# A change to a kernel

A Trainium2 kernel in Tile for eight cores. Each change is traced through the code before it is run; then its result is given, and at the end why.

## The inputs

From the reference program:

~~~python
kernel_name = 'mk_sandwich_d1_jaxref_r8_5de0bf'
~~~

The reference program's inputs, by name, type and shape, before any split over the cores:

~~~text
L0_attn_x: bfloat16 [4, 1024, 128]
L0_attn_ln_g: bfloat16 [128]
L0_attn_ln_b: bfloat16 [128]
L0_attn_wq: bfloat16 [128, 1024]
L0_attn_bq: bfloat16 [1024]
L0_attn_wk: bfloat16 [128, 1024]
L0_attn_bk: bfloat16 [1024]
L0_attn_wv: bfloat16 [128, 1024]
L0_attn_bv: bfloat16 [1024]
L0_attn_w0: bfloat16 [1024, 128]
L0_attn_b0: bfloat16 [128]
L0_ffn_router_w: bfloat16 [8, 128]
L0_ffn_lora_down: bfloat16 [8, 16, 128]
L0_ffn_lora_up: bfloat16 [8, 128, 16]
~~~

## The kernel

This version passes the check below. Lines that stand in the diff are not repeated here, as marked.

~~~python
import concourse.bass as bass
import concourse.tile as tile
from concourse import mybir
from concourse.dve_ops import TENSOR_TENSOR_REDUCE_ADD_MIN
from concourse.kernels.custom_comms.operand import get_peer_info
from concourse.libnrt import PhysicalAddress
from concourse.replica_groups import logical_to_physical_core_id
BF = mybir.dt.bfloat16
F32 = mybir.dt.float32
U32 = mybir.dt.uint32
ALU = mybir.AluOpType
ACT = mybir.ActivationFunctionType
X = mybir.AxisListType.X
ET = mybir.EngineType
GROUPS = [list(range(8))]
# ... lines 16 to 22 stand in the diff
        "L0_attn_wq": (None, "hbm"),
        "L0_attn_wk": (None, "hbm"),
        "L0_attn_wv": (None, "hbm"),
        "L0_attn_bq": ("hbm",),
        "L0_attn_bk": ("hbm",),
    }
def _peer(arm, rank):
    phys = logical_to_physical_core_id(arm.logical - arm.logical % 8 + rank, arm.node_id_4)
    info = get_peer_info(arm.pa, PhysicalAddress.from_phys(phys, node_id=arm.node_id_4))
    return info.peer_pid, info.peer_routing_id, info.peer_dma_mask
def _engines_between(arm, src, dst):
    base = arm.logical - arm.logical % 8
# ... lines 35 to 45 stand in the diff
    es = contextlib.ExitStack()
    with es:
        cp = es.enter_context(tc.sbuf_pool(name="const", bufs=1))
        wp = es.enter_context(tc.sbuf_pool(name="work", bufs=2))
        jp = es.enter_context(tc.sbuf_pool(name="junkp", bufs=4))
        ptp = es.enter_context(tc.sbuf_pool(name="pt", bufs=6))
        ps_s = es.enter_context(tc.psum_pool(name="ps_s", bufs=4))
# ... lines 53 to 59 stand in the diff
        weffr = cp.tile([128, 2, 128], BF, name="weffr")
        x_sb = cp.tile([128, NB, 128], BF, name="x_sb")
        xv = x_d[0].rearrange("(t p) e -> p t e", p=128)
        wq = cp.tile([128, 512], BF, name="wq")
        wk = cp.tile([128, 512], BF, name="wk")
        wv = cp.tile([128, 512], BF, name="wv")
        small = cp.tile([128, 18], BF, name="small")
        w0 = cp.tile([128, 8, 128], BF, name="w0")
        b0b = cp.tile([128, 128], BF, name="b0b")
        x_own = cp.tile([128, 4, 128], BF, name="x_own")
        rw = cp.tile([8, 128], BF, name="rw")
# ... lines 71 to 85 stand in the diff
        emask = cp.tile([128, 8], F32, name="emask")
        epst = cp.tile([128, 2], F32, name="epst")
        kb = cp.tile([128, 4, 1024], BF, name="kb")
        qT = cp.tile([128, 4, 1024], BF, name="qT")
        kT = cp.tile([128, 4, 1024], BF, name="kT")
        qa = cp.tile([128, 4, 1024], BF, name="qa")
        ka = cp.tile([128, 4, 1024], BF, name="ka")
        va = cp.tile([128, NB, 8, 65], BF, name="va")
        smallf = cp.tile([128, 10], F32, name="smallf")
        ONES = 0x3F803F80
        nc.vector.memset(ident[:], 0.0)
        nc.vector.memset(epst[:, 0:1], EPS)
        nc.vector.memset(epst[:, 1:2], EPS * EPS)
        mhalf = cp.tile([128, 4], F32, name="mhalf")
        nc.vector.memset(mhalf[:], -0.5)
        nc.vector.memset(mask[:], 0.0)
        nc.vector.memset(maskT[:], 0.0)
        nc.gpsimd.affine_select(out=ident[:], in_=ident[:], compare_op=ALU.not_equal, fill=1.0,
                                base=0, pattern=[[-1, 128]], channel_multiplier=1)
        nc.gpsimd.affine_select(out=mask[:, 0:128], in_=mask[:, 0:128], compare_op=ALU.is_ge, fill=-1e30,
                                base=0, pattern=[[1, 128]], channel_multiplier=-1)
# ... lines 107 to 114 stand in the diff
        nc.gpsimd.memset(emask[:], 1.0)
        nc.gpsimd.affine_select(out=emask[:], in_=emask[:], compare_op=ALU.is_ge, fill=0.0,
                                base=0, pattern=[[-16, 8]], channel_multiplier=1)
        nc.gpsimd.affine_select(out=emask[:], in_=emask[:], compare_op=ALU.is_ge, fill=0.0,
                                base=15, pattern=[[16, 8]], channel_multiplier=-1)
        mv = cp.tile([128, NB, 2], F32, name="mv")
        lnv = cp.tile([128, NB], F32, name="lnv")
        rs = cp.tile([128, NB], F32, name="rs")
        zn = cp.tile([128, NB, 128], BF, name="zn")
        xnT = cp.tile([128, NB * 128], BF, name="xnT")
        xhb = cp.tile([128, 4, 128], F32, name="xhb")
        mvo = cp.tile([128, 4, 2], F32, name="mvo")
        own = cp.tile([128, 4, 128], F32, name="own")
        w0o = cp.tile([128, 4, 128], BF, name="w0o")
        weff = cp.tile([128, 128], BF, name="weff")
        rwT = cp.tile([128, 8], BF, name="rwT")
        luT = cp.tile([128, 128], BF, name="luT")
        coll = es.enter_context(tc.collective(replica_groups=GROUPS, sems=9,
                                              shared_outs=[r[:] for r in rcv] + [g[:] for g in gb] + [weffr[:]]))
        es.enter_context(tc.manual_schedule(engines={ET.PE, ET.Activation, ET.DVE}))
        def ln_stats(hh):
            ts = range(hh * 4, hh * 4 + 4)
            sts = []
            for t in ts:
                st = wp.tile([128, 6], F32, name="st", bufs=4)
                nc.vector.bn_stats(out=st[:], in_=x_sb[:, t])
                sts.append(st)
            for t, st in zip(ts, sts):
                nc.vector.bn_aggr(out=mv[:, t], in_=st[:])
            tsl = slice(hh * 4, hh * 4 + 4)
            nc.scalar.activation(out=lnv[:, tsl], in_=mv[:, tsl, 1], func=ACT.Ln, bias=epst[:, 1:2], scale=1.0 + EPS)
            nc.scalar.activation(out=rs[:, tsl], in_=lnv[:, tsl], func=ACT.Exp, scale=-0.5)
        def ln_apply(hh):
            pT = ps_m.tile([128, 4, 128], BF, name="pT", tag="m")
            for t in range(hh * 4, hh * 4 + 4):
                nc.vector.tensor_scalar(out=zn[:, t], in0=x_sb[:, t], scalar1=mv[:, t, 0:1], scalar2=rs[:, t:t + 1],
                                        op0=ALU.subtract, op1=ALU.mult)
# ... lines 152 to 191 stand in the diff
                junk = jp.tile([128, 512], BF, name="junk")
# ... lines 193 to 259 stand in the diff
            hov = ho[i][:, g * 256:(g + 1) * 256].rearrange("p (h d) -> p h d", h=4)
            rz = wp.tile([128, 4], F32, name="rz")
            if i == ORDER[-1]:
# ... lines 263 to 360 stand in the diff
                    n = sum(_engines_between(arm, s, 0) for s in range(1, 8))
                    coll.wait_inc(coll.sems[4 + t], n, acquire=[gb[t][:, 1:8]])
                else:
                    p = _peer(arm, 0)
                    coll.remote_dma(gb[t][:, r], gb[t][:, 0], remote_sem=coll.sems[4 + t], pid=p[0], routing_id=p[1],
                                    dma_engine_mask=p[2])
            state.setdefault("stored", []).append(t)
        def store(t):
            ov = out_d[:, :, :].rearrange("b (t h p) e -> t h p b e", h=2, p=128)[t]
            for arm in tc.SwitchCoreId([ET.SP], n=128):
                if arm.logical % 8 == 0:
                    for h in range(2):
                        nc.sync.dma_start(out=ov[h], in_=gb[t][:].rearrange("p (b h) e -> h p b e", h=2)[h])
        def prep_late():
# ... lines 375 to 394 stand in the diff
            bias = cp.tile([128, 128], F32, name="bias")
            nc.vector.tensor_tensor(out=bias[:], in0=pb[:], in1=b0b[:], op=ALU.add)
            for s in (3, 0, 1, 2):
# ... lines 398 to 404 stand in the diff
            nc.vector.tensor_copy(out=rwT[:], in_=prw[:, 0:8])
            nc.vector.tensor_copy(out=luT[:], in_=prw[:, 8:136])
# ... lines 407 to 413 stand in the diff
            nc.vector.tensor_copy(out=lg[:], in_=plg[:])
            top = cp.tile([128, 8], F32, name="top")
            nc.vector.max(out=top[:], in_=lg[:])
            neg = cp.tile([128, 1], F32, name="neg")
# ... lines 418 to 440 stand in the diff
            nc.gpsimd.tensor_copy(out=weffr[:, 0], in_=weffs[:])
            for arm in tc.SwitchCoreId([ET.Pool], n=128):
                p = _peer(arm, (arm.logical % 8) ^ 1)
# ... lines 444 to 505 stand in the diff
~~~

## The check

Each version is built for the chip and then run in the instruction-level simulator with its race detector on. The run must end, and the outputs must be finite and agree with the reference within bounds. A version can fail by a data race, a semaphore race, a deadlock, NaN or inf, wrong values, a read of memory that it has not written, or a refusal by the build. The simulator fills memory that was never written with NaN and refuses most reads of bytes that still belong to an earlier tile. Tile gives a tile its slot at its first write; tiles of one tag take their slots in the order in which the code first writes them, while other ready work may be reordered; a deadlock over slots is found when the kernel is built. The race detector takes semaphore waits and drains, with what follows from them, as order. Queue order serves between TensorE's matmuls and transposes, except in the row-tile case below; on another engine it does not order a compute instruction's write after an earlier compute instruction's read, whatever the distance. It also counts as data races, when nothing orders them, two engines on one PSUM bank and 32-partition quadrant, reads included; two matmuls from different row tiles of one tiling mode into one bank and quadrant; and two Pool instructions in which different Q7 cores both read or both write the same 16 partitions, the cores being counted from each operand's start partition. A wait on an engine's compute instruction covers its earlier compute instructions. Most reads of SBUF or PSUM bytes last written under another tensor's name are refused, padding included.

## Change 1, to the kernel above

~~~diff
--- before.py
+++ after.py
@@ -16,7 +16,6 @@
 EPS = 1e-5
 NB = 8
 ORDER = (7, 6, 0, 1, 2, 3, 4, 5)
-LEAD = 0.85
 def input_shard_spec():
     return {
         "L0_attn_x": (("core_a", "core_b"), None, None),
@@ -35,11 +34,22 @@
     a, b = (PhysicalAddress.from_phys(logical_to_physical_core_id(base + r, arm.node_id_4), node_id=arm.node_id_4)
             for r in (src, dst))
     return bin(get_peer_info(a, b).peer_dma_mask).count("1")
+class Clock:
+    def __init__(self):
+        self.pe = self.dve = self.act = self.pool = 0.0
+        self.s = [0.0] * 4
+        self.si = 0
+        self.tp = [0.0] * 2
+        self.ti = 0
+        self.o = 0.0
+    def on(self, eng, ns, after=0.0):
+        t = max(getattr(self, eng), self.pe, after) + ns
+        setattr(self, eng, t)
+        return t
 def kernel(tc, ins, outs):
     nc = tc.nc
     x_d, out_d = ins["L0_attn_x"], outs[0]
-    pid = nc.partition_id()
-    half = nc.snap(pid % 2)
+    half_v = nc.vector.snap(nc.vector.partition_id() % 2)
     def col(d):
         return d[:].rearrange("(c p) -> p c", p=128)
     import contextlib
@@ -53,7 +63,7 @@
         ps_t = es.enter_context(tc.psum_pool(name="ps_t", bufs=2))
         ps_o = es.enter_context(tc.psum_pool(name="ps_o", bufs=1))
         ps_m = es.enter_context(tc.psum_pool(name="ps_m", bufs=1))
-        snd = [cp.tile([128, 128], BF, name=f"snd{t}") for t in range(4)]
+        snd = [cp.tile([128, 2, 128], BF, name=f"snd{t}") for t in range(4)]
         rcv = [cp.tile([128, 128], BF, name=f"rcv{t}") for t in range(4)]
         gb = [cp.tile([128, 8, 128], BF, name=f"gb{t}") for t in range(4)]
         weffs = cp.tile([128, 128], BF, name="weffs")
@@ -71,15 +81,15 @@
         ld = cp.tile([128, 128], BF, name="ld")
         lu = cp.tile([128, 8, 16], BF, name="lu")
         nc.sync.dma_start(out=x_sb[:, 4:8], in_=xv[:, 4:8])
-        nc.scalar.dma_start(out=small[:, 0:1], in_=col(ins["L0_attn_ln_g"]))
-        nc.scalar.dma_start(out=small[:, 1:2], in_=col(ins["L0_attn_ln_b"]))
-        nc.scalar.dma_start(out=x_sb[:, 0:4], in_=xv[:, 0:4])
+        nc.gpsimd.dma_start(out=small[:, 0:1], in_=col(ins["L0_attn_ln_g"]))
+        nc.gpsimd.dma_start(out=small[:, 1:2], in_=col(ins["L0_attn_ln_b"]))
+        nc.gpsimd.dma_start(out=small[:, 2:6], in_=col(ins["L0_attn_bq"]))
+        nc.gpsimd.dma_start(out=small[:, 6:10], in_=col(ins["L0_attn_bk"]))
+        nc.scalar.preload_act_table_set("natural_log_exp_and_others")
         nc.sync.dma_start(out=wq[:], in_=ins["L0_attn_wq"][:, :])
         nc.sync.dma_start(out=wk[:], in_=ins["L0_attn_wk"][:, :])
-        nc.scalar.dma_start(out=small[:, 2:6], in_=col(ins["L0_attn_bq"]))
-        nc.scalar.dma_start(out=small[:, 6:10], in_=col(ins["L0_attn_bk"]))
+        nc.sync.dma_start(out=x_sb[:, 0:4], in_=xv[:, 0:4])
         nc.sync.dma_start(out=wv[:], in_=ins["L0_attn_wv"][:, :])
-        nc.scalar.preload_act_table_set("natural_log_exp_and_others")
         ident = cp.tile([128, 128], BF, name="ident")
         mask = cp.tile([128, 1024], BF, name="mask")
         maskT = cp.tile([128, 128], BF, name="maskT")
@@ -107,8 +117,8 @@
         nc.gpsimd.affine_select(out=maskT[:], in_=maskT[:], compare_op=ALU.is_ge, fill=-1e30,
                                 base=0, pattern=[[-1, 128]], channel_multiplier=1)
         nc.gpsimd.tensor_copy(out=smallf[:, 0:2], in_=small[:, 0:2])
+        nc.gpsimd.tensor_copy(out=smallf[:, 2:10], in_=small[:, 2:10])
         nc.gpsimd.memset(kb[0:64].rearrange("p c n -> p (c n)").bitcast(U32), 0)
-        nc.gpsimd.tensor_copy(out=smallf[:, 2:10], in_=small[:, 2:10])
         nc.gpsimd.memset(kb[0:1].rearrange("p c n -> p (c n)").bitcast(U32), ONES)
         nc.gpsimd.memset(ka[64:65].rearrange("p c n -> p (c n)").bitcast(U32), ONES)
         nc.gpsimd.memset(va[:, :, :, 64:65], 1.0)
@@ -152,40 +162,65 @@
                 nc.tensor.transpose(pT[:, t - hh * 4], zn[:, t], ident[:])
             nc.scalar.activation(out=xnT[:, hh * 512:(hh + 1) * 512], in_=pT[:].rearrange("p t e -> p (t e)"),
                                  func=ACT.Identity, scale=smallf[:, 0:1], bias=smallf[:, 1:2])
-        def evac(on_act, out, in_, bias):
-            if on_act:
+        m = Clock()
+        done = set()
+        def less_busy():
+            return "act" if m.act <= m.dve + 100 else "dve"
+        def evac(eng, out, in_, bias):
+            if eng == "act":
                 nc.scalar.activation(out=out, in_=in_, func=ACT.Identity, bias=bias)
             else:
                 nc.vector.tensor_scalar(out=out, in0=in_, scalar1=bias, scalar2=None, op0=ALU.add)
-        def proj_qk(c, n, q_act, k_act):
+        def proj_qk(c, n):
             sl = slice(n * 512, (n + 1) * 512)
-            p = ps_s.tile([128, 512], F32, name="pq", tag="s")
-            nc.tensor.matmul(p[:], lhsT=wq[:, c * 128:(c + 1) * 128], rhs=xnT[:, sl], start=True, stop=True)
-            evac(q_act, qT[:, c, sl], p[:], smallf[:, 2 + c:3 + c])
-            p2 = ps_s.tile([128, 512], F32, name="pk", tag="s")
-            nc.tensor.matmul(p2[:], lhsT=wk[:, c * 128:(c + 1) * 128], rhs=xnT[:, sl], start=True, stop=True)
-            evac(k_act, kT[:, c, sl], p2[:], smallf[:, 6 + c:7 + c])
-            nc.sync.dma_start(out=qa[0:64, c, sl], in_=qT[0:64, c, sl])
-            nc.sync.dma_start(out=ka[0:64, c, sl], in_=kT[0:64, c, sl])
-            nc.sync.dma_start(out=kb[64:128, c, sl], in_=kT[64:128, c, sl])
+            for w, dst, b in ((wq, qT, 2), (wk, kT, 6)):
+                p = ps_s.tile([128, 512], F32, name="pqk", tag="s")
+                nc.tensor.matmul(p[:], lhsT=w[:, c * 128:(c + 1) * 128], rhs=xnT[:, sl], start=True, stop=True)
+                m.pe = max(m.pe, m.s[m.si]) + 266
+                eng = less_busy()
+                evac(eng, dst[:, c, sl], p[:], smallf[:, b + c:b + 1 + c])
+                m.s[m.si] = m.on(eng, 571 if eng == "act" else 658)
+                m.si = (m.si + 1) % 4
+            if c % 2:
+                cs = slice(c - 1, c + 1)
+                nc.sync.dma_start(out=ka[0:64, cs, sl], in_=kT[0:64, cs, sl])
+                nc.sync.dma_start(out=kb[64:128, cs, sl], in_=kT[64:128, cs, sl])
+                nc.sync.dma_start(out=qa[0:64, cs, sl], in_=qT[0:64, cs, sl])
+                for i in range(n * 4, n * 4 + 4):
+                    ready[i, c // 2] = max(m.act, m.dve) + 3500
+            done.add(("qk", c, n))
         def proj_v(j):
             p = ps_t.tile([128, 512], F32, name="pv", tag="tp")
             nc.tensor.matmul(p[:], lhsT=xnT[:, j * 128:(j + 1) * 128], rhs=wv[:], start=True, stop=True)
-            nc.scalar.copy(out=va[:, j, :, 0:64], in_=p[:].rearrange("p (h d) -> p h d", h=8))
+            m.pe = max(m.pe, m.tp[m.ti]) + 266
+            eng = less_busy()
+            (nc.scalar.copy if eng == "act" else nc.vector.tensor_copy)(
+                out=va[:, j, :, 0:64], in_=p[:].rearrange("p (h d) -> p h d", h=8))
+            m.tp[m.ti] = m.on(eng, 478 if eng == "act" else 598)
+            m.ti = 1 - m.ti
+            done.add(("v", j))
         nmb = {}
         nm1 = {}
+        ready = {}
         def visit(i, tiles):
             sps = []
-            for (c, hh, s, n) in tiles:
+            m.pe += 110
+            for k, (c, hh, s, n) in enumerate(tiles):
                 rows = slice(hh * 64, hh * 64 + 64)
                 sp = ps_s.tile([128, 512], F32, name="sp", tag="s")
                 nc.tensor.matmul(sp[:, 0:n], lhsT=qT[rows, c, i * 128:(i + 1) * 128],
                                  rhs=kT[rows, c, i * 128 + s:i * 128 + s + n], start=True, stop=True)
                 sps.append(sp)
+                if k % 2 == 0:
+                    m.pe = max(m.pe, m.s[m.si], m.s[(m.si + 1) % 4]) + n * 0.513 + 4
+                m.s[m.si] = m.on("dve", n * 1.04 + 73)
+                m.si = (m.si + 1) % 4
+            m.pe += 110
             w = (NB - i) * 128
             if i not in nmb:
-                nmb[i] = wp.tile([128, 8], BF, name="nmb")
+                nmb[i] = wp.tile([128, 8], BF, name="nmb", bufs=3)
                 nm1[i] = wp.tile([128, 8], F32, name="nm1") if w > 512 else None
+                nc.gpsimd.memset(nmb[i][:], 0.0)
             for sp, (c, hh, s, n) in zip(sps, tiles):
                 h = hh * 4 + c
                 last = s + n == w
@@ -193,67 +228,51 @@
                 nc.vector.custom_op(TENSOR_TENSOR_REDUCE_ADD_MIN, out=junk[:, 0:n], in0=sp[:, 0:n],
                                     in1=mask[:, s:s + n], s0=3e38 if s == 0 else nm1[i][:, h:h + 1], s1=-1.0,
                                     accum_out=(nmb if last else nm1)[i][:, h:h + 1])
-        def finish_max(i):
+        def finish_max(i, hf):
             isl = slice(i * 128, (i + 1) * 128)
-            pm = ps_m.tile([8, 128], BF, name="pm", tag="m")
-            nc.tensor.transpose(pm[:], nmb[i][:], ident[:])
-            nmr = wp.tile([8, 128], BF, name="nmr")
+            cs = slice(hf * 2, hf * 2 + 2)
+            pm = ps_m.tile([128, 128], BF, name="pm", tag="m")
+            for hh in range(2):
+                nc.tensor.transpose(pm[hh * 64:hh * 64 + 2, :], nmb[i][:, hh * 4 + hf * 2:hh * 4 + hf * 2 + 2], ident[:])
+            m.pe += 140
+            nmr = wp.tile([128, 128], BF, name="nmr")
             nc.vector.tensor_copy(out=nmr[:], in_=pm[:])
-            nc.sync.dma_start(out=qa[64:65, :, isl], in_=nmr[0:4])
-            nc.sync.dma_start(out=qT[0:1, :, isl], in_=nmr[4:8])
-        def a_visits(i):
-            w = (NB - i) * 128
-            if w > 512:
-                return [[(c, hh, s, min(512, w - s)) for s in range(0, w, 512) for hh in range(2)] for c in range(4)]
-            return [[(cc, hh, 0, w) for cc in (c, c + 1) for hh in range(2)] for c in (0, 2)]
-        a_steps = []
-        fin_at = {}
-        for i in ORDER:
-            for v in a_visits(i):
-                a_steps.append((sum(n for (_, _, _, n) in v) + 75 * len(v), lambda i=i, v=v: visit(i, v)))
-            fin_at[i] = len(a_steps)
-        a_state = {"n": 0, "done": 0, "pend": []}
-        def run_a():
-            k = a_state["n"]
-            a_steps[k][1]()
-            for i in a_state["pend"]:
-                finish_max(i)
-            a_state["pend"] = [i for i in ORDER if fin_at[i] == k + 1]
-            a_state["n"] += 1
-            a_state["done"] += a_steps[k][0]
-            if a_state["n"] == len(a_steps):
-                flush_max()
-        def flush_max():
-            for i in a_state["pend"]:
-                finish_max(i)
-            a_state["pend"] = []
+            m.on("dve", 131)
+            nc.sync.dma_start(out=qa[64:65, cs, isl], in_=nmr[0:2])
+            nc.sync.dma_start(out=qT[0:1, cs, isl], in_=nmr[64:66])
+            ready[i, hf] = max(ready[i, hf], m.dve + 2800)
         hT = {}
         ho = {}
         state = {"o": None}
         def st_exp(i, blocks):
             isl = slice(i * 128, (i + 1) * 128)
             tp = ps_t.tile([128, 4, 128], F32, name="tp", tag="tp")
+            m.pe = max(m.pe, m.tp[m.ti])
             for k, (c, hh, j) in enumerate(blocks):
                 kk, qq, K = (ka, qa, 65) if hh == 0 else (kb, qT, 128)
                 if j == i:
                     nc.tensor.matmul(tp[:, k], lhsT=ident[:], rhs=maskT[:], start=True, stop=False)
+                    m.pe += 69
                 nc.tensor.matmul(tp[:, k], lhsT=kk[0:K, c, j * 128:(j + 1) * 128], rhs=qq[0:K, c, isl],
                                  start=j != i, stop=True)
+                m.pe += 69
             pt = ptp.tile([128, 4, 128], BF, name="pt")
             nc.scalar.activation(out=pt[:], in_=tp[:], func=ACT.Exp, scale=0.125)
-            return pt
+            m.tp[m.ti] = m.on("act", 478, m.pe + 100)
+            m.ti = 1 - m.ti
+            return pt, m.act + 100
         def av(i, blocks, pt):
             for k, (c, hh, j) in enumerate(blocks):
                 h = c * 2 + hh
                 hx = h % 4
                 if hx == 0 and j == i:
                     state["o"] = ps_o.tile([128, 4, 65], F32, name="op")
+                    m.pe = max(m.pe, m.o)
                 op = state["o"]
                 nc.tensor.matmul(op[:, hx], lhsT=pt[:, k], rhs=va[:, j, h], start=j == i, stop=j == NB - 1)
+                m.pe += 36
                 if hx == 3 and j == NB - 1:
                     norm(i, h // 4, op)
-                    if h == 7:
-                        start_tail(i)
         def norm(i, g, op):
             if g == 0:
                 ho[i] = wp.tile([128, 512], BF, name="ho")
@@ -263,98 +282,111 @@
                 nc.vector.reciprocal(out=rz[:], in_=op[:, :, 64])
                 nc.vector.tensor_tensor(out=hov, in0=op[:, :, 0:64], in1=rz[:].unsqueeze(2).to_broadcast([128, 4, 64]),
                                         op=ALU.mult)
-                return
-            oe = wp.tile([128, 4, 65], F32, name="oe")
-            nc.scalar.copy(out=oe[:], in_=op[:])
-            nc.vector.reciprocal(out=rz[:], in_=oe[:, :, 64])
-            nc.gpsimd.tensor_tensor(out=hov, in0=oe[:, :, 0:64], in1=rz[:].unsqueeze(2).to_broadcast([128, 4, 64]),
-                                    op=ALU.mult)
+                m.o = t = m.on("dve", 530, m.pe + 100)
+            else:
+                oe = wp.tile([128, 4, 65], F32, name="oe")
+                nc.scalar.copy(out=oe[:], in_=op[:])
+                m.o = m.on("act", 268, m.pe + 100)
+                nc.vector.reciprocal(out=rz[:], in_=oe[:, :, 64])
+                nc.gpsimd.tensor_tensor(out=hov, in0=oe[:, :, 0:64], in1=rz[:].unsqueeze(2).to_broadcast([128, 4, 64]),
+                                        op=ALU.mult)
+                m.on("dve", 94, m.act)
+                t = m.on("pool", 570, m.dve + 100)
+            if g == 1:
+                gens.append([tail(i), t + 100])
         gens = []
-        now = {"n": 0}
-        def start_tail(i):
-            gens.append([tail(i), now["n"] + 3])
-        def advance(force=False):
-            for g in list(gens):
-                if force or g[1] <= now["n"]:
-                    try:
-                        d = next(g[0])
-                        g[1] = now["n"] + (d or 2)
-                    except StopIteration:
-                        gens.remove(g)
+        def step(g):
+            try:
+                g[1] = next(g[0])
+            except StopIteration:
+                gens.remove(g)
         def tail(i):
             t = i // 2
-            if t not in hT:
+            first = t not in hT
+            if first:
                 hT[t] = wp.tile([128, 2, 4, 128], BF, name="hT")
-                first = True
-            else:
-                first = False
             ph = ps_m.tile([128, 4, 128], BF, name="ph", tag="m")
             for c in range(4):
                 nc.tensor.transpose(ph[:, c], ho[i][:, c * 128:(c + 1) * 128], ident[:])
+            m.pe += 4 * 69
             nc.vector.tensor_copy(out=hT[t][:, i % 2], in_=ph[:])
+            m.on("dve", 330)
             if first:
                 return
-            yield
+            yield m.dve + 100
             po = ps_m.tile([128, 2, 128], F32, name="po", tag="m")
             for bb in range(2):
                 for c in range(4):
                     nc.tensor.matmul(po[:, bb], lhsT=hT[t][:, bb, c], rhs=w0o[:, c], start=c == 0, stop=c == 3)
-            nc.scalar.copy(out=snd[t][:], in_=po[:, bass.ds(1 - half, 1)].rearrange("p o e -> p (o e)"))
-            nc.vector.tensor_tensor(out=own[:, t], in0=po[:, bass.ds(half, 1)].rearrange("p o e -> p (o e)"),
+            m.pe += 8 * 69
+            nc.scalar.copy(out=snd[t][:], in_=po[:])
+            nc.vector.tensor_tensor(out=own[:, t], in0=po[:, bass.ds(half_v, 1)].rearrange("p o e -> p (o e)"),
                                     in1=xhb[:, t], op=ALU.add)
+            m.on("dve", 200)
+            m.on("act", 270)
             for arm in tc.SwitchCoreId([ET.Pool], n=128):
-                p = _peer(arm, (arm.logical % 8) ^ 1)
-                coll.remote_dma(rcv[t][:], snd[t][:], remote_sem=coll.sems[t], pid=p[0], routing_id=p[1],
+                r = arm.logical % 8
+                p = _peer(arm, r ^ 1)
+                coll.remote_dma(rcv[t][:], snd[t][:, 1 - r % 2], remote_sem=coll.sems[t], pid=p[0], routing_id=p[1],
                                 dma_engine_mask=p[2])
             coll.wait_inc(coll.sems[t], 16, acquire=[rcv[t][:]])
-            yield 6
+            m.on("pool", 500, m.act)
+            yield m.act + 3000
             yield from post(t)
         def rsqrt(out, var):
             nc.gpsimd.tensor_scalar(out=out, in0=var, scalar1=EPS, scalar2=None, op0=ALU.add)
             nc.gpsimd.tensor_tensor(out=out, in0=out, in1=mhalf[:, 0:out.shape[1]], op=ALU.pow)
         def stats(in_, name):
             st = wp.tile([128, 6], F32, name=name + "st")
-            m = wp.tile([128, 2], F32, name=name + "mv")
+            mm = wp.tile([128, 2], F32, name=name + "mv")
             r = wp.tile([128, 1], F32, name=name + "r")
             nc.vector.bn_stats(out=st[:], in_=in_)
-            nc.vector.bn_aggr(out=m[:], in_=st[:])
-            rsqrt(r[:], m[:, 1:2])
-            return m, r
+            nc.vector.bn_aggr(out=mm[:], in_=st[:])
+            rsqrt(r[:], mm[:, 1:2])
+            m.on("dve", 410)
+            m.on("pool", 600, m.dve)
+            return mm, r
         def post(t):
-            e = nc.vector if t == ORDER[-1] // 2 else nc.gpsimd
+            fast = t == ORDER[-1] // 2
+            e, en = (nc.vector, "dve") if fast else (nc.gpsimd, "pool")
+            c_tt, c_ts = (202, 256) if fast else (381, 763)
             y = wp.tile([128, 128], F32, name="y", bufs=4)
             e.tensor_tensor(out=y[:], in0=own[:, t], in1=rcv[t][:], op=ALU.add)
-            yield
-            m, r = stats(y[:], "pa")
-            yield
+            yield m.on(en, c_tt) + 100
+            mm, r = stats(y[:], "pa")
+            yield m.pool + 100
             x1 = wp.tile([128, 128], F32, name="x1", bufs=4)
-            e.tensor_scalar(out=x1[:], in0=y[:], scalar1=m[:, 0:1], scalar2=r[:], op0=ALU.subtract, op1=ALU.mult)
+            e.tensor_scalar(out=x1[:], in0=y[:], scalar1=mm[:, 0:1], scalar2=r[:], op0=ALU.subtract, op1=ALU.mult)
             e.tensor_tensor(out=x1[:], in0=x1[:], in1=x_own[:, t], op=ALU.add)
-            yield 3
-            m, r = stats(x1[:], "pb")
-            yield
+            yield m.on(en, c_tt + c_ts + 100) + 100
+            mm, r = stats(x1[:], "pb")
+            yield m.pool + 100
             z = wp.tile([128, 128], BF, name="z", bufs=4)
-            e.tensor_scalar(out=z[:], in0=x1[:], scalar1=m[:, 0:1], scalar2=r[:], op0=ALU.subtract, op1=ALU.mult)
-            yield 3
+            e.tensor_scalar(out=z[:], in0=x1[:], scalar1=mm[:, 0:1], scalar2=r[:], op0=ALU.subtract, op1=ALU.mult)
+            yield m.on(en, c_ts) + 100
             pz = ps_m.tile([128, 128], BF, name="pz", tag="m")
             nc.tensor.transpose(pz[:], z[:], ident[:])
+            m.pe += 70
             zT = wp.tile([128, 128], BF, name="zT", bufs=4)
             nc.vector.tensor_copy(out=zT[:], in_=pz[:])
-            yield
+            yield m.on("dve", 131, m.pe + 100) + 100
             if t == 0:
                 yield from gates(zT)
             while not state.get("weff"):
-                yield
+                yield m.pe + 1000
             pf = ps_m.tile([128, 128], F32, name="pf", tag="m")
             nc.tensor.matmul(pf[:], lhsT=zT[:], rhs=weff[:], start=True, stop=False)
             nc.tensor.matmul(pf[:], lhsT=zT[:], rhs=ident[:], start=False, stop=True)
+            m.pe += 140
             f = wp.tile([128, 128], F32, name="f", bufs=4)
             nc.vector.tensor_copy(out=f[:], in_=pf[:])
-            m, r = stats(f[:], "pf")
-            yield 3
+            m.on("dve", 300, m.pe + 100)
+            mm, r = stats(f[:], "pf")
+            yield m.pool + 100
             f2 = wp.tile([128, 128], F32, name="f2")
-            e.tensor_scalar(out=f2[:], in0=f[:], scalar1=m[:, 0:1], scalar2=r[:], op0=ALU.subtract, op1=ALU.mult)
+            e.tensor_scalar(out=f2[:], in0=f[:], scalar1=mm[:, 0:1], scalar2=r[:], op0=ALU.subtract, op1=ALU.mult)
             e.tensor_tensor(out=gb[t][:, 0], in0=f2[:], in1=x1[:], op=ALU.add)
+            m.on(en, c_tt + c_ts + 100)
             for arm in tc.SwitchCoreId([ET.Pool], n=128):
                 r = arm.logical % 8
                 if r == 0:
@@ -375,20 +407,23 @@
             nc.sync.dma_start(out=w0[:], in_=ins["L0_attn_w0"][:, :].rearrange("(c p) e -> p c e", p=128))
             nc.sync.dma_start(out=small[:, 10:18], in_=col(ins["L0_attn_bv"]))
             nc.sync.dma_start(out=b0b[:], in_=ins["L0_attn_b0"][:].partition_broadcast(128))
-            nc.sync.dma_start(out=x_own[:], in_=x_d[0].rearrange("(t h p) e -> h p t e", h=2, p=128)[bass.ds(half, 1)]
+            half_s = nc.sync.snap(nc.sync.partition_id() % 2)
+            nc.sync.dma_start(out=x_own[:], in_=x_d[0].rearrange("(t h p) e -> h p t e", h=2, p=128)[bass.ds(half_s, 1)]
                               .rearrange("o p t e -> (o p) t e"))
             nc.sync.dma_start(out=rw[:], in_=ins["L0_ffn_router_w"][:, :])
             nc.sync.dma_start(out=ld[:], in_=ins["L0_ffn_lora_down"][:, :, :].rearrange("e r h -> (e r) h"))
             nc.sync.dma_start(out=lu[:], in_=ins["L0_ffn_lora_up"][:, :, :].rearrange("e h r -> h e r"))
-            yield
+            yield m.pe + 7000
             bvb = cp.tile([128, 8, 128], BF, name="bvb")
             ro = cp.tile([128, 4], F32, name="ro")
-            nc.vector.tensor_copy(out=mvo[:], in_=mv[:].rearrange("p (t h) s -> p t h s", h=2)[:, :, bass.ds(half, 1)]
+            nc.vector.tensor_copy(out=mvo[:], in_=mv[:].rearrange("p (t h) s -> p t h s", h=2)[:, :, bass.ds(half_v, 1)]
                                   .rearrange("p t o s -> p t (o s)"))
             rsqrt(ro[:], mvo[:, :, 1])
             nc.gpsimd.tensor_copy(out=bvb[:], in_=small[:, 10:18].unsqueeze(2).to_broadcast([128, 8, 128]))
-            nc.vector.tensor_copy(out=w0o[:], in_=w0[:, bass.ds(half * 4, 4)])
-            yield 4
+            nc.vector.tensor_copy(out=w0o[:], in_=w0[:, bass.ds(half_v * 4, 4)])
+            m.on("pool", 2000)
+            m.on("dve", 300)
+            yield m.pool + 200
             pb = ps_m.tile([128, 128], F32, name="pb", tag="m")
             for c in range(8):
                 nc.tensor.matmul(pb[:], lhsT=bvb[:, c], rhs=w0[:, c], start=c == 0, stop=c == 7)
@@ -398,7 +433,8 @@
                 nc.gpsimd.tensor_scalar(out=xhb[:, s], in0=x_own[:, s], scalar1=mvo[:, s, 0:1], scalar2=ro[:, s:s + 1],
                                         op0=ALU.subtract, op1=ALU.mult)
                 nc.gpsimd.tensor_tensor(out=xhb[:, s], in0=xhb[:, s], in1=bias[:], op=ALU.add)
-            yield
+            m.on("pool", 4800, m.dve)
+            yield m.pe + 300
             prw = ps_m.tile([128, 136], BF, name="prw", tag="m")
             nc.tensor.transpose(prw[:, 0:8], rw[:], ident[0:8, 0:8])
             nc.tensor.transpose(prw[:, 8:136], lu[:].rearrange("p e r -> p (e r)"), ident[:])
@@ -407,7 +443,7 @@
         def gates(zT0):
             z0b = cp.tile([128, 128], BF, name="z0b")
             nc.gpsimd.tensor_copy(out=z0b[:], in_=zT0[:, 0:1].to_broadcast([128, 128]))
-            yield
+            yield m.on("pool", 200) + 100
             plg = ps_m.tile([128, 8], F32, name="plg", tag="m")
             nc.tensor.matmul(plg[:], lhsT=z0b[:], rhs=rwT[:], start=True, stop=True)
             lg = cp.tile([128, 8], F32, name="lg")
@@ -418,23 +454,24 @@
             nc.gpsimd.tensor_scalar(out=neg[:], in0=top[:, 0:1], scalar1=-1.0, scalar2=None, op0=ALU.mult)
             sel = cp.tile([128, 8], F32, name="sel")
             nc.gpsimd.tensor_scalar(out=sel[:], in0=lg[:], scalar1=top[:, 1:2], scalar2=None, op0=ALU.is_ge)
-            yield
+            m.on("dve", 350, m.pe + 100)
+            yield m.on("pool", 300, m.dve) + 100
             ex = cp.tile([128, 8], F32, name="ex")
             nc.scalar.activation(out=ex[:], in_=lg[:], func=ACT.Exp, bias=neg[:])
-            yield
+            yield m.on("act", 193) + 100
             nc.gpsimd.tensor_tensor(out=ex[:], in0=ex[:], in1=sel[:], op=ALU.mult)
             em = cp.tile([128, 8], F32, name="em")
             nc.gpsimd.tensor_tensor(out=em[:], in0=ex[:], in1=emask[:], op=ALU.mult)
-            yield
+            yield m.on("pool", 400) + 100
             zs = cp.tile([128, 3], F32, name="zs")
             nc.vector.tensor_reduce(out=zs[:, 0:1], in_=ex[:], axis=X, op=ALU.add)
             nc.vector.tensor_reduce(out=zs[:, 1:2], in_=em[:], axis=X, op=ALU.add)
             nc.vector.reciprocal(out=zs[:, 2:3], in_=zs[:, 0:1])
-            yield
+            yield m.on("dve", 400) + 100
             ldg = cp.tile([128, 128], BF, name="ldg")
             nc.gpsimd.tensor_scalar(out=ldg[:], in0=ld[:], scalar1=zs[:, 1:2], scalar2=zs[:, 2:3], op0=ALU.mult,
                                     op1=ALU.mult)
-            yield 3
+            yield m.on("pool", 763) + 100
             pw = ps_m.tile([128, 128], F32, name="pw", tag="m")
             nc.tensor.matmul(pw[:], lhsT=ldg[:], rhs=luT[:], start=True, stop=True)
             nc.vector.tensor_copy(out=weffs[:], in_=pw[:])
@@ -444,62 +481,96 @@
                 coll.remote_dma(weffr[:, 1], weffs[:], remote_sem=coll.sems[8], pid=p[0], routing_id=p[1],
                                 dma_engine_mask=p[2])
             coll.wait_inc(coll.sems[8], 16, acquire=[weffr[:, 1]])
-            yield 6
-            nc.gpsimd.tensor_copy(out=weff[:], in_=weffr[:, bass.ds(half, 1)].rearrange("p o e -> p (o e)"))
+            yield m.on("pool", 700, m.dve) + 3000
+            nc.vector.tensor_copy(out=weff[:], in_=weffr[:, bass.ds(half_v, 1)].rearrange("p o e -> p (o e)"))
             state["weff"] = True
-            yield
+            yield m.on("dve", 200) + 100
+        def a_visits(i):
+            w = (NB - i) * 128
+            if w > 512:
+                return [[(c, hh, s, min(512, w - s)) for s in range(0, w, 512) for hh in range(2)] for c in range(4)]
+            return [[(cc, hh, 0, w) for cc in (c, c + 1) for hh in range(2)] for c in (0, 2)]
+        a_q = [(i, v) for i in ORDER for v in a_visits(i)]
+        b_q = []
+        for i in ORDER:
+            blocks = [(c, hh, j) for c in range(4) for hh in range(2) for j in range(i, NB)]
+            b_q += [(i, blocks[k:k + 4]) for k in range(0, len(blocks), 4)]
+        c_q = [("qk", 0, 0), ("qk", 1, 0), ("v", 7), ("v", 6), ("qk", 2, 0), ("qk", 3, 0)] + [("v", j) for j in range(5, -1, -1)]
+        fin = []
+        av_q = []
+        def a_start():
+            i, v = a_q[0]
+            n = 0 if i < 4 else 1
+            if any(("qk", c, k) not in done for (c, _, _, _) in v for k in {n, 1}):
+                return None
+            return max(m.pe, m.s[m.si], m.s[(m.si + 1) % 4])
+        def b_start():
+            i, blocks = b_q[0]
+            hf = max(c for (c, _, _) in blocks) // 2
+            if (i, hf) not in fin_done or len(av_q) >= 4:
+                return None
+            return max(m.pe, m.tp[m.ti], ready[i, hf])
+        fin_done = set()
         ln_stats(1)
         ln_stats(0)
         ln_apply(1)
-        proj_qk(0, 1, True, False)
+        m.act = m.pe = m.dve = m.pool = 8000.0
+        proj_qk(0, 1)
         ln_apply(0)
+        m.dve += 1000
         for c in range(1, 4):
-            proj_qk(c, 1, True, c % 2 == 1)
-        for j in (7, 6):
-            proj_v(j)
-        run_a()
-        run_a()
-        proj_qk(0, 0, True, True)
-        run_a()
-        proj_qk(1, 0, True, True)
-        run_a()
-        proj_v(5)
-        proj_qk(2, 0, True, True)
-        run_a()
-        proj_qk(3, 0, True, True)
+            proj_qk(c, 1)
         late = prep_late()
-        gens.append([late, 1])
-        next(late)
-        vs = [4, 3, 2, 1, 0]
-        b_steps = []
-        for i in ORDER:
-            blocks = [(c, hh, j) for c in range(4) for hh in range(2) for j in range(i, NB)]
-            for k in range(0, len(blocks), 4):
-                b_steps.append((i, blocks[k:k + 4]))
-        first = {i: min(k for k, b in enumerate(b_steps) if b[0] == i) for i in ORDER}
-        total_a = sum(s[0] for s in a_steps)
-        base = a_state["done"]
-        pend = []
-        for n, (i, blocks) in enumerate(b_steps):
-            now["n"] = n
-            while a_state["n"] < len(a_steps) and (
-                    a_state["done"] - base < (total_a - base) * n / (LEAD * len(b_steps)) or a_state["n"] <= fin_at[i]):
-                if vs and i == 0 or len(vs) > 5 - n:
-                    proj_v(vs.pop(0)) if vs else None
-                run_a()
-            while vs and i == 0:
-                proj_v(vs.pop(0))
-            pend.append((i, blocks, st_exp(i, blocks)))
-            if len(pend) > 2:
-                av(*pend.pop(0))
-            advance()
-            while a_state["n"] == len(a_steps) and state.get("stored"):
+        gens.append([late, next(late)])
+        while a_q or b_q or c_q or av_q or fin:
+            for f in list(fin):
+                if f[0] <= m.pe:
+                    fin.remove(f)
+                    finish_max(f[1], f[2])
+                    fin_done.add((f[1], f[2]))
+            for g in list(gens):
+                if g[1] <= m.pe:
+                    step(g)
+            while not a_q and state.get("stored"):
                 store(state["stored"].pop(0))
-        for p in pend:
-            now["n"] += 1
-            av(*p)
-            advance()
+            cand = []
+            if a_q and (t := a_start()) is not None:
+                cand.append((t, m.dve - m.pe - 200, "a"))
+            if b_q and (t := b_start()) is not None:
+                cand.append((t, m.act - m.pe, "b"))
+            if av_q and all(("v", j) in done for (_, _, j) in av_q[0][2]):
+                cand.append((max(m.pe, av_q[0][0]), -1e9, "v"))
+            if c_q:
+                cand.append((max(m.pe, m.s[m.si], min(m.act, m.dve)), m.act - m.pe, "c"))
+            if not cand:
+                nxt = [f[0] for f in fin]
+                m.pe = max(m.pe, min(nxt))
+                continue
+            t, _, k = min(cand, key=lambda q: (max(q[0], m.pe + 30), q[1]))
+            if fin and min(f[0] for f in fin) < t:
+                m.pe = max(m.pe, min(f[0] for f in fin))
+                continue
+            if k == "a":
+                i, v = a_q.pop(0)
+                visit(i, v)
+                c, _, s, n = v[-1]
+                if c % 2 and s + n == (NB - i) * 128:
+                    fin.append((m.dve + 100, i, c // 2))
+            elif k == "b":
+                i, blocks = b_q.pop(0)
+                m.pe = max(m.pe, t)
+                pt, at = st_exp(i, blocks)
+                av_q.append((at, i, blocks, pt))
+            elif k == "v":
+                at, i, blocks, pt = av_q.pop(0)
+                m.pe = max(m.pe, at)
+                av(i, blocks, pt)
+            else:
+                it = c_q.pop(0)
+                (proj_qk if it[0] == "qk" else proj_v)(*it[1:])
         while gens:
-            advance(force=True)
+            g = min(gens, key=lambda g: g[1])
+            m.pe = max(m.pe, g[1])
+            step(g)
             while state.get("stored"):
                 store(state["stored"].pop(0))
~~~

### Trace

1. Hunks in order.
- `LEAD` goes and a `Clock` model arrives, which is Python only. `half` becomes `half_v` on DVE and `half_s` on SP.
- `snd[t]` grows to `[128, 2, 128]`.
- Input DMAs move from the ACT queue to Pool and SP, and the `smallf[:, 2:10]` copy moves up.
- `proj_qk` uses one PSUM name `pqk`, tag `s`, and batches its DMAs over two `c`. `proj_v` picks ACT or DVE.
- `visit` gives `nmb` bufs=3 and a Pool memset.
- `finish_max(i, hf)` uses `pm` `[128, 128]` in tag `m`, `nmr` `[128, 128]`, and partitions 0:2 and 64:66.
- `st_exp`, `av`, `norm`, `tail`, `post`, `prep_late` and `gates` gain clock updates. The `weff` copy moves to DVE. The remote DMA sends `snd[t][:, 1 - r % 2]`.
- The driver becomes a simulated list scheduler over `a_q`, `b_q`, `c_q`, `av_q`, `fin` and `gens`.

2. Registers. `half_v` feeds only DVE instructions: `own`, `mvo`, `w0o`, `weff`. `half_s` feeds only `nc.sync.dma_start(out=x_own...)`. The ACT copy into `snd` now has no dynamic slice. Every use matches its engine.

3. Exchange. The sender with r=0 sends index 1, and r=1 sends index 0. The old form was `1 - half`, the same half. `snd[t][:]` is written in full by `nc.scalar.copy(out=snd[t][:], in_=po[:])`, shape [128,2,128] on both sides. The wait of 16 is unchanged. `snd` grows by 256 bytes for each of 4 tiles, which is small. This closes.

4. Startup. `smallf[:, 2:10]` reads `small[:, 2:10]`, whose writers are the two Pool DMAs issued before it, and Tile tracks them. `x_sb[:, 0:4]` is loaded on SP before `ln_stats(0)`. This closes.

5. `proj_qk` DMAs. At c=1 the slice is `cs = 0:2`, and at c=3 it is 2:4. Both members of each pair are written by then, because n=1 runs c=0,1,2,3 and `c_q` holds qk 0, 1, 2, 3 in order. Does the write of `qT[0:1, cs, isl]` come before `qa` has copied row 0? `finish_max` is queued only after visits of the odd `c`, and `a_start` requires `("qk", c, k)` in `done`. The `qa` copy is therefore earlier in the code and the dependency is tracked. The hh=0 visits of both `c` also precede it.

6. `nmb` columns. `visit` writes column `h = hh*4 + c`. For hf=0 `finish_max` reads columns 0:2 and 4:6, and for hf=1 columns 2:4 and 6:8. Each pair is written by the visits of c up to `2*hf+1`. The sources of the transposes are sound.

7. PSUM slots. Banks are `ps_s` 4, `ps_t` 2, `ps_o` 1 and `ps_m` 1, which makes 8. A wide visit makes two chunks by two `hh`, so 4 tiles; a narrow one makes two `c` by two `hh`, also 4. DVE frees each in the same visit. Every tag `m` tile is written and evacuated inside one generator step or one call of `ln_apply` or `finish_max`. `pt` has 6 slots, and `len(av_q) >= 4` stops further exps. No PE or DVE cycle over these slots appears.

8. `nmb` slots. The order is 7, 6, 0, 1, so `nmb[1]` needs `nmb[7]` released by `finish_max(7, 1)`. That entry enters `fin` at `m.dve + 100`. Later visits wait on `m.s` values taken from DVE time, and the loop first moves `m.pe` to any `fin` entry earlier than the pick. Several visits of 6 and 0 lie between. This closes too.

9. Scheduler end cases. With no candidate, `min(nxt)` needs a nonempty `fin`. While `a_q` has entries, either it is startable or `c_q` still holds the missing qk, which is itself a candidate. When `a_q` is empty, the missing maxima are in `fin`. Blocked `av` entries lack only a `v` from `c_q`. No Python failure is seen.

10. Late preparation. The first `next(late)` comes with `m.pe` near 11000, so its second step falls near 18000 and the third near 20000. `tail(6)` needs `ready[6, 1]`, roughly 23200, then two exps, av and a 570 Pool charge, and then another step before `po`. `w0o` and `xhb` are therefore written first, by estimate. `weff` is guarded by `while not state.get("weff")`.

11. `finish_max`, the first call, i=7, hf=0. `pm = ps_m.tile([128, 128], BF, name="pm", tag="m")`. The loop writes, at hh=0, `pm[0:2, :]` from `nmb[:, 0:2]`, and at hh=1, `pm[64:66, :]` from `nmb[:, 4:6]`. Each transpose of a [128, 2] input gives two output partitions. Starts 0 and 64 are legal column tiles.

12. Then `nc.vector.tensor_copy(out=nmr[:], in_=pm[:])` reads all 128 partitions, 256 bytes each. Who writes `pm` partitions 2..63 and 66..127? The old code had `pm` `[8, 128]` filled by a transpose of all eight columns. The new one writes only four rows, and no memset of `pm` stands between. The new Pool memset covers `nmb`, whose columns are not the missing rows. Could the transpose touch the rest of its quadrant? The Trainium skill's PSUM page says that for inactive partitions of a written quadrant the data is untouched. So nothing fills them.

13. What those bytes hold: `ps_m` has one slot, last used by `pT` `[128, 4, 128]` BF from `ln_apply(0)`, 1024 bytes on all 128 partitions. Rows 2..63 of `pm` were last written under the name `pT`. The check refuses such a read. That the DMAs take only `nmr[0:2]` and `nmr[64:66]` does not help, because the DVE read comes earlier.

14. Ranking. The copy of `pm[:]` is met on every schedule at the first `finish_max`, before any output. The build-time risks (slot deadlock) closed in steps 7 and 8, and step 10 rests on an estimate of later times. The forecast is a refused read of another tile's bytes in PSUM.

Verdict before the run: it reads memory that it has not written, or goes out of bounds (chance of passing: 6 in 100).

### Result

The version read memory that it had not written, or went out of bounds.

~~~text
concourse.bass_interp.WorkerFailure: Worker process crashed during simulation: 1 (exit code 1), 2 (exit code 1), 3 (exit code 1), 4 (exit code 1), 5 (exit code 1), 6 (exit code 1), 7 (exit code 1), 8 (exit code 1)
Worker 1 raised RuntimeError: Attempt to read data for psum tensor pm_336 (id: 21) accessed memory that's potentially conflicting with
- pT_253 (line 158, id: 4)
(The other workers' errors are in this exception's `raised`, and on stderr.)
~~~

## Trying a fix

Steps 11 to 13 found this fault: `pm_336` is the `pm` that `nc.vector.tensor_copy(out=nmr[:], in_=pm[:])` reads whole, and `pT_253` is the earlier tile under its unwritten rows. A repair can confine the DVE read to rows 0:2 and 64:66.

~~~diff
--- before.py
+++ after.py
@@ -237,5 +237,6 @@
             m.pe += 140
             nmr = wp.tile([128, 128], BF, name="nmr")
-            nc.vector.tensor_copy(out=nmr[:], in_=pm[:])
+            for hh in range(2):
+                nc.vector.tensor_copy(out=nmr[hh * 64:hh * 64 + 2, :], in_=pm[hh * 64:hh * 64 + 2, :])
             m.on("dve", 131)
             nc.sync.dma_start(out=qa[64:65, cs, isl], in_=nmr[0:2])
~~~

Each copy now reads exactly the two rows that one transpose wrote, and the DMAs take exactly those rows of `nmr`. Input and output start on the same partition. No slot or instruction order changes apart from one more DVE copy, and the `Clock` charges stay as they were, so the driver makes the same choices. What remains is a fault later in the run that the first one hid, for instance in the exchange or the tails; the recount of step 10's estimate keeps `w0o` and `xhb` ahead of `po`. Chance of passing: 84 in 100.

The patched version passed the check.

The run confirms that confining the read to rows 0:2 and 64:66 removes the refusal and that it hid no later fault that the check reports; the patched version was not run on a chip. The patch removes the refused read. The rows that the two DMAs take hold the same values with and without it, so it only quiets the check. It gives up the single evacuating copy: each `finish_max` now issues two on DVE, while `m.on("dve", 131)` still charges once. Clearing `pm` on DVE before the transposes, written as 4-byte words because a VectorE memset of PSUM needs a 4-byte dtype, was another place to mend; it was not run.

## Why change 1 failed

The deciding rule comes from the check: most reads of bytes last written under another tensor's name are refused, even where the values are later discarded. Before the change one transpose of all eight columns filled `pm` `[8, 128]`, so the copy of the whole tile read only written rows.

On a chip the stale rows would reach only `nmr` rows that neither DMA reads, since they take `nmr[0:2]` and `nmr[64:66]`. By the code only the checker objects; this was not run on a chip.

The trace in hindsight. The forecast before the first run was right, and by the real cause; steps 11 to 13 decided it.

Step 10 estimates about 750 too high in "`m.pe` near 11000" and, as a due time, in "near 18000". Recounted from 8000 through the four `proj_qk` calls, `m.pe` is 10245, so the second step of `prep_late` is due at 17245. Its conclusion does not turn on this.

The build of the failing version completed, so there was no slot deadlock, since those are found at build. Its message settled nothing about faults after the refused read. The patched version passed with the same driver choices, so no second fault showed there, as step 14 had named none.

To carry over. When a change makes the writes of a tile cover only part of it, compare the bytes written with the bytes that each later instruction reads; bytes discarded later still count as read.
